# A change to a kernel

A Trainium2 kernel in raw Bass for eight cores. Each change is traced through the code before it is run; then its result is given, and at the end why.

## The inputs

From the reference program:

~~~python
kernel_name = 'mk_seq_postln_d1_jaxref_4096_555321'
def setup_inputs(seed: int = 0):
    np.random.seed(seed)
    _w = jnp.asarray
    def _L0_attn_setup():
        import jax, jax.numpy as jnp
        import numpy as np
        BLOCK_H = 32
        BLOCK_W = 32
        N_FEAT = 4096
        K_FEAT = 4096
        key = jax.random.key(seed)
        k1, k2, k3 = jax.random.split(key, 3)
        data = jax.random.normal(k1, (4, 1024, K_FEAT), dtype=jnp.float32)
        weight = jax.random.normal(k2, (N_FEAT, K_FEAT), dtype=jnp.float32) * 0.02
        nb, kb = (N_FEAT // BLOCK_H, K_FEAT // BLOCK_W)
        block_pattern = jax.random.randint(k3, (nb, kb), 0, 2, dtype=jnp.int32)
        mask = jnp.repeat(jnp.repeat(block_pattern, BLOCK_H, axis=0), BLOCK_W, axis=1)
        return {'data': data, 'weight': weight, 'mask': mask}
    _L0_attn_in = _L0_attn_setup()
    def _L0_ffn_setup():
        import jax, jax.numpy as jnp
        import numpy as np
        OUT, IN = (4096, 4096)
        PACKED = (OUT * IN + 1) // 2
        def _dequant_weight(weight_packed, scale, zero_point):
            low = (weight_packed & 15).astype(jnp.float32)
            high = (weight_packed >> 4 & 15).astype(jnp.float32)
            unpacked = jnp.stack([low, high], axis=1).reshape(-1)
            w = unpacked[:OUT * IN].reshape(OUT, IN)
            return (w - zero_point) * scale
        key = jax.random.key(seed)
        k1, k2, k3, k4, k5 = jax.random.split(key, 5)
        x = jax.random.normal(k1, (4, 2048, IN), dtype=jnp.float32)
        weight_packed = jax.random.randint(k2, (PACKED,), 0, 256, dtype=jnp.int32)
        scale = jax.random.uniform(k3, (OUT, 1), dtype=jnp.float32) * 0.01 + 0.0001
        zero_point = jax.random.uniform(k4, (OUT, 1), dtype=jnp.float32) * 8.0
        bias = jax.random.normal(k5, (OUT,), dtype=jnp.float32) * 0.02
        return {'x': x, 'weight_packed': weight_packed, 'scale': scale, 'zero_point': zero_point, 'bias': bias}
    _L0_ffn_in = _L0_ffn_setup()
    _d = {
        "L0_attn_data": _L0_attn_in["data"],
        "L0_attn_weight": _L0_attn_in["weight"],
        "L0_attn_mask": _L0_attn_in["mask"],
        "L0_ffn_weight_packed": _L0_ffn_in["weight_packed"],
        "L0_ffn_scale": _L0_ffn_in["scale"],
        "L0_ffn_zero_point": _L0_ffn_in["zero_point"],
        "L0_ffn_bias": _L0_ffn_in["bias"],
    }
    _x0 = _d["L0_attn_data"]
    _d["L0_attn_data"] = jax.random.normal(jax.random.fold_in(jax.random.key(seed), 1), (2, 4096, 4096), dtype=_x0.dtype)
    del _x0
    return _d
~~~

## The kernel

This version passes the check below.

~~~python
import numpy as np
from contextlib import ExitStack
import concourse.bass as bass
import concourse.mybir as mybir
from concourse.bass_utils import run_bass_kernel_spmd
F32 = mybir.dt.float32
BF16 = mybir.dt.bfloat16
I32 = mybir.dt.int32
AF = mybir.ActivationFunctionType
ALU = mybir.AluOpType
AX = mybir.AxisListType
N_CORES = 8
KAPPA = 0.5 ** 0.5
def build_program(D, SC):
    assert D == 4096 and SC == 1024
    C = 32
    HW = 512
    NV0 = 1
    NCG = 8
    NCH = 8
    nc = bass.Bass("TRN2", target_bir_lowering=False,
                   dynamic_dma_scratch_size=1024)
    t_xk = nc.dram_tensor("xk", [NCG, 128, 4 * SC], F32, kind="ExternalInput")
    t_w0 = nc.dram_tensor("w0", [NCG, 128, 512 * NV0], F32, kind="ExternalInput")
    t_w2 = nc.dram_tensor("w2", [4, 128, 1024], F32, kind="ExternalInput")
    t_w1 = nc.dram_tensor("w1", [C - NV0 - 1, 2, 128, 2048], F32, kind="ExternalInput")
    t_mk = nc.dram_tensor("mk", [C, 2, 128, 2048], I32, kind="ExternalInput")
    t_pk = nc.dram_tensor("pk", [NCH, 8, 64, 2048], I32, kind="ExternalInput")
    t_szb = nc.dram_tensor("szb", [NCH, 3 * HW], F32, kind="ExternalInput")
    t_sh = nc.dram_tensor("sh", [128, 1], I32, kind="ExternalInput")
    t_out = nc.dram_tensor("out", [SC, D], F32, kind="ExternalOutput")
    with ExitStack() as st_:
        E = st_.enter_context
        xbuf = E(nc.sbuf_tensor("xbuf", [128, 2 * C * HW], BF16))
        hbuf = E(nc.sbuf_tensor("hbuf", [128, 2 * C * HW], BF16))
        ring = E(nc.sbuf_tensor("ring", [128, 20480], F32))
        acc = E(nc.sbuf_tensor("acc", [128, 3072], F32))
        ones = E(nc.sbuf_tensor("ones", [128, 128], F32))
        invd = E(nc.sbuf_tensor("invd", [128, 1], F32))
        one1 = E(nc.sbuf_tensor("one1", [128, 1], F32))
        epsk = E(nc.sbuf_tensor("epsk", [128, 1], F32))
        bmr = E(nc.sbuf_tensor("bmr", [128, 2 * 2 * C], F32))
        bm = E(nc.sbuf_tensor("bm", [128, 4 * C], F32))
        shs = E(nc.sbuf_tensor("shs", [128, 1], I32))
        epsc = E(nc.sbuf_tensor("epsc", [128, 1], F32))
        mv1 = E(nc.sbuf_tensor("mv1", [128, 16], F32))
        nv1 = E(nc.sbuf_tensor("nv1", [128, 8], F32))
        rr1 = E(nc.sbuf_tensor("rr1", [128, 8], F32))
        esum = E(nc.sbuf_tensor("esum", [128, 8], F32))
        st2 = E(nc.sbuf_tensor("st2", [128, 128], F32))
        red2 = E(nc.sbuf_tensor("red2", [128, 16], F32))
        mv2 = E(nc.sbuf_tensor("mv2", [128, 16], F32))
        nv2 = E(nc.sbuf_tensor("nv2", [128, 8], F32))
        rr2 = E(nc.sbuf_tensor("rr2", [128, 8], F32))
        nm2 = E(nc.sbuf_tensor("nm2", [128, 8], F32))
        ring_bf = ring.bitcast(BF16)
        ring_i = ring.bitcast(I32)
        hst = hbuf.bitcast(F32)
        x_i = xbuf.bitcast(I32)
        x_f = xbuf.bitcast(F32)
        h_i = hbuf.bitcast(I32)
        ps = [E(nc.psum_tensor("ps%d" % i, [128, HW], F32)) for i in range(8)]
        RB_WM, RB_WR, RB_MR = 0, 32768, 57344
        def f32_at(byte, n):
            return ring[:, byte // 4: byte // 4 + n]
        def i32_at(byte, n):
            return ring_i[:, byte // 4: byte // 4 + n]
        def bf_at(byte, n):
            return ring_bf[:, byte // 2: byte // 2 + n]
        def wm_w(v, c):
            o = 4096 * (v % 4) + 128 * c
            return ring_bf[:, o: o + 128]
        def xt(h, c):
            o = C * HW * h + HW * c
            return xbuf[:, o: o + HW]
        def ht(h, v):
            o = C * HW * h + HW * v
            return hbuf[:, o: o + HW]
        def slab(v):
            return bf_at(RB_WR + 1024 * v, HW) if v < 24 else bf_at(1024 * (v - 24), HW)
        def slab4(k):
            return bf_at(RB_WR + 4096 * k, 4 * HW) if k < 6 else bf_at(4096 * (k - 6), 4 * HW)
        def hct(j, n):
            o = 2 * D * (j // 2) + 2 * HW * n + j % 2
            return bass.AP(xbuf, o, [[2 * C * HW, 128], [2, HW]])
        def x2_cols(j, c0, cn):
            o = 2 * D * (j // 2) + 2 * c0 + j % 2
            return bass.AP(xbuf, o, [[2 * C * HW, 128], [2, cn]])
        def h_tok(h, v, j):
            o = C * HW * h + HW * v + 256 * (j // 2) + j % 2
            return bass.AP(hbuf, o, [[2 * C * HW, 128], [2, 128]])
        def acc_tok(o, j):
            return bass.AP(acc, o + 256 * (j // 2) + j % 2, [[3072, 128], [2, 128]])
        def stg_at(k):
            return 24576 // 4 + 1024 * (k % 2)
        def tmp(t):
            return f32_at(8192 + 2048 * t, HW)
        def fout(j, half):
            b = RB_MR if j % 2 == 0 else 16384
            return f32_at(b + 8192 * half, 2048)
        def out_cols(j, c0, cn):
            return bass.AP(t_out, D * (256 * (j // 2) + j % 2) + c0, [[2 * D, 128], [1, cn]])
        def bcrow(n, r):
            o = 1536 * (n % 2) + HW * r
            return acc[:, o: o + HW]
        def acc_s(h):
            return acc[:, HW * h: HW * (h + 1)]
        def acc_q(h):
            return acc[:, SC + HW * h: SC + HW * (h + 1)]
        def acc_e(h):
            o = 2 * D * h + 3584
            return x_f[:, o: o + HW]
        def acc_e_tok(h, j):
            o = 2 * D * h + 3584 + 256 * (j // 2) + j % 2
            return bass.AP(x_f, o, [[C * HW, 128], [2, 128]])
        def sqb(i):
            return acc[:, 2 * SC + HW * (i % 2): 2 * SC + HW * (i % 2 + 1)]
        def ures(n, j):
            return f32_at(16384 + 2048 * (j % 4), HW) if n < NCH - 1 else tmp(2 + j % 2)
        def tslot(n, j):
            return j % 4 if n < NCH - 1 else j % 2
        def junk(t):
            return bf_at(8192 + 2048 * t, HW)
        def idx(v, h):
            if v < C - 4:
                return 2 * v + h
            return 2 * (C - 4) + 4 * h + (v - (C - 4))
        vh = sorted(((v, h) for v in range(C) for h in range(2)), key=lambda a: idx(*a))
        NWC = NCG + 4 + 2 * (C - NV0 - 1)
        def wchunk(v, j):
            return NCG + j if v == NV0 else NCG + 4 + 2 * (v - NV0 - 1) + j
        def w0_at(g):
            return RB_WR + 2048 * (g % 4)
        def w2_at(j):
            return RB_WR + 8192 + 4096 * j
        def wslot(v, j):
            return (2 * (v - NV0 - 1) + j) % 3
        def wturn(v, j):
            return (2 * (v - NV0 - 1) + j) // 3
        def bank1(v, h):
            return (2 * v + h) % 8
        BANK2 = (2, 4, 6, 1, 5, 7, 0, 3)
        def sem(name):
            return E(nc.semaphore(name))
        q_sh = sem("q_shift")
        q_x = [sem("q_x%d" % i) for i in range(4)]
        q_xl = [sem("q_x_last%d" % i) for i in range(2)]
        q_m = [sem("q_mask%d" % i) for i in range(3)]
        q_w0 = [sem("q_w_beside_x%d" % i) for i in range(4)]
        q_w2 = [sem("q_w_quarter%d" % i) for i in range(4)]
        q_w = [sem("q_w%d" % i) for i in range(3)]
        q_pk = [sem("q_packed%d" % i) for i in range(3)]
        q_bc = [sem("q_rows%d" % i) for i in range(2)]
        q_tr = [sem("q_token_order%d" % i) for i in range(2 * NCH)]
        q_out = [sem("q_out%d" % i) for i in range(4)]
        s_cst = sem("s_constants")
        s_az = sem("s_acc_zeroed")
        s_red = sem("s_mask_reduced")
        s_bm = sem("s_block_mask")
        s_xc = sem("s_x_cast")
        s_rt = sem("s_x_regrouped")
        s_wf = sem("s_w_masked")
        s_g1 = sem("s_gemm1")
        s_ev = sem("s_h_evicted")
        s_sq = sem("s_h_squared")
        s_as = sem("s_acc_sum")
        s_aq = sem("s_acc_squares")
        s_mb = sem("s_mean_bcast")
        s_st = sem("s_stats_columns")
        s_sc = sem("s_stats_scaled")
        s_nv = sem("s_negvar1")
        s_ln = sem("s_logvar1")
        s_r = sem("s_rstd1")
        s_cen = sem("s_h_centered")
        s_ea = sem("s_acc_centered")
        s_em = sem("s_centered_cols")
        s_es = sem("s_centered_sum")
        s_zs = sem("s_zero_scaled")
        s_tp = sem("s_h_blocks_turned")
        s_un = sem("s_unpacked")
        s_cast = sem("s_slab_cast")
        s_slab = sem("s_slab_free")
        s_g2 = sem("s_gemm2")
        s_a, s_b, s_c, s_x2 = sem("s_epi_scaled"), sem("s_epi_zero"), sem("s_epi_res"), sem("s_epi_x2")
        s_q2 = sem("s_squares2")
        s_red2, s_mv2, s_nv2 = sem("s_sums2"), sem("s_means2"), sem("s_negvar2")
        s_ln2, s_r2, s_nm2 = sem("s_logvar2"), sem("s_rstd2"), sem("s_shift2")
        s_fa, s_fv = sem("s_final_scalar"), sem("s_final_vector")
        blk = E(nc.Block())
        @blk.sync
        def _(e):
            def load_mask(i):
                if i >= 3:
                    e.wait_ge(s_red, i - 2)
                e.dma_start(out=i32_at(RB_MR + 8192 * (i % 3), 2048),
                            in_=t_mk.ap()[i // 2, i % 2]).then_inc(q_m[i % 3], 16)
            def load_x(g):
                if g >= 4:
                    e.wait_ge(s_xc, g - 3)
                if g < NCG - 1:
                    e.dma_start(out=hst[:, 4096 * (g % 4): 4096 * (g % 4 + 1)],
                                in_=t_xk.ap()[g]).then_inc(q_x[g % 4], 16)
                else:
                    for k in range(2):
                        o = 4096 * (g % 4) + 2048 * k
                        e.dma_start(out=hst[:, o: o + 2048],
                                    in_=t_xk.ap()[g][:, 2048 * k: 2048 * (k + 1)]
                                    ).then_inc(q_xl[k], 16)
            def load_w0(g):
                if g >= 4:
                    e.wait_ge(s_wf, g - 3)
                e.dma_start(out=f32_at(w0_at(g), 512), in_=t_w0.ap()[g]).then_inc(q_w0[g % 4], 16)
            def load_w_quarter(j):
                e.dma_start(out=f32_at(w2_at(j), 1024), in_=t_w2.ap()[j]).then_inc(q_w2[j], 16)
            def load_w(v, j):
                i = 2 * (v - NV0 - 1) + j
                e.wait_ge(s_wf, (NCG, NCG + 2, NCG + 4)[i] if i < 3 else NCG + 4 + i - 2)
                e.dma_start(out=f32_at(RB_WR + 8192 * (i % 3), 2048),
                            in_=t_w1.ap()[v - NV0 - 1, j]).then_inc(q_w[i % 3], 16)
            def load_rows(n):
                if n < 2:
                    e.wait_ge(s_st, 2)
                    e.wait_ge(s_mb, 2)
                    e.wait_ge(s_aq, 2 * C)
                else:
                    e.wait_ge(s_x2, 8 * (n - 1))
                e.dma_start(out=acc[:, 1536 * (n % 2): 1536 * (n % 2 + 1)],
                            in_=bass.AP(t_szb, 1536 * n, [[0, 128], [1, 1536]])
                            ).then_inc(q_bc[n % 2], 16)
            def move_h(n, h):
                k = 2 * n + h
                e.wait_ge(s_tp, k + 1)
                if n >= 7:
                    e.wait_ge(s_em, h + 1)
                o = stg_at(k)
                for a in range(4):
                    for b in range(4):
                        e.dma_start(
                            out=x_i[32 * b: 32 * b + 32, 2 * D * h: 2 * D * (h + 1)].rearrange(
                                "p (u n a w) -> p u n a w", u=2, n=NCH, a=4)[:, :, n, a, :],
                            in_=ring_i[32 * a: 32 * a + 32, o: o + 1024].rearrange(
                                "p (u b w) -> p u b w", u=2, b=4)[:, :, b, :]
                            ).then_inc(q_tr[k], 16)
            e.dma_start(out=shs[:], in_=t_sh.ap()).then_inc(q_sh, 16)
            for i in range(2 * NV0):
                load_mask(i)
            for g in range(NCG):
                if g == NCG - 1:
                    load_mask(2 * NV0)
                    load_mask(2 * NV0 + 1)
                load_x(g)
                load_w0(g)
            for j in range(4):
                load_w_quarter(j)
            for v in range(NV0 + 1, C):
                load_mask(2 * v)
                load_mask(2 * v + 1)
                load_w(v, 0)
                load_w(v, 1)
            load_rows(0)
            load_rows(1)
            move_h(0, 0)
            move_h(0, 1)
            for n in range(1, NCH):
                if n >= 2:
                    load_rows(n)
                move_h(n, 0)
                move_h(n, 1)
            for j in range(7):
                for half in range(2):
                    e.wait_ge(s_fv if half == 0 else s_fa, j + 1)
                    e.dma_start(out=out_cols(j, 2048 * half, 2048),
                                in_=fout(j, half)).then_inc(q_out[2 * (j % 2) + half], 16)
            for q in range(2):
                e.wait_ge(s_fv, 8 + q)
                e.dma_start(out=out_cols(7, 1024 * q, 1024),
                            in_=fout(7, 0)[:, 1024 * q: 1024 * (q + 1)]).then_inc(q_out[2], 16)
            for i in range(4):
                e.wait_ge(q_out[i], 64 if i < 2 else 80)
        @blk.gpsimd
        def _(e):
            e.memset(acc[:, 0: 2 * SC], 0.0).then_inc(s_az, 1)
            e.wait_ge(s_az, 1)
            def add_stats(i):
                v, h = vh[i]
                e.wait_ge(s_ev, i + 1)
                if v > 0:
                    e.wait_ge(s_as, idx(v - 1, h) + 1)
                e.tensor_tensor(acc_s(h), acc_s(h), ht(h, v), ALU.add).then_inc(s_as, 1)
                e.wait_ge(s_sq, i + 1)
                if v > 0:
                    e.wait_ge(s_aq, idx(v - 1, h) + 1)
                e.tensor_tensor(acc_q(h), acc_q(h), sqb(i), ALU.add).then_inc(s_aq, 1)
            def add_centered(h, v):
                e.wait_ge(s_cen, C * h + v + 1)
                if v == 1:
                    e.wait_ge(s_g1, 60 + 4 * h)
                    e.tensor_tensor(acc_e(h), ht(h, 0), ht(h, 1), ALU.add).then_inc(s_ea, 1)
                else:
                    e.wait_ge(s_ea, (C - 1) * h + v - 1)
                    e.tensor_tensor(acc_e(h), acc_e(h), ht(h, v), ALU.add).then_inc(s_ea, 1)
            def scale_zero(n):
                e.wait_ge(q_bc[n % 2], 16 * (n // 2 + 1))
                e.tensor_tensor(bcrow(n, 1), bcrow(n, 1), bcrow(n, 0), ALU.mult).then_inc(s_zs, 1)
            for i in range(2 * C - 4):
                add_stats(i)
            cuts = (1, 6, 11, 12, C)
            for t in range(4):
                add_stats(2 * C - 4 + t)
                for v in range(cuts[t], cuts[t + 1]):
                    add_centered(0, v)
            scale_zero(0)
            for v in range(1, C):
                add_centered(1, v)
            for n in range(1, NCH):
                scale_zero(n)
        @blk.vector
        def _(e):
            def reduce_mask(i):
                e.wait_ge(q_m[i % 3], 16 * (i // 3 + 1))
                src = i32_at(RB_MR + 8192 * (i % 3), 2048).rearrange("p (b n) -> p b n", b=2)
                e.tensor_reduce(bmr[:, 2 * i: 2 * i + 2], src, AX.X, ALU.add).then_inc(s_red, 1)
                e.wait_ge(s_red, i + 1)
                e.tensor_scalar(bm[:, 2 * i: 2 * i + 2], bmr[:, 2 * i: 2 * i + 2],
                                0.0, None, ALU.is_gt).then_inc(s_bm, 1)
            def cast_x(g):
                e.wait_ge(q_x[g % 4], 16 * (g // 4 + 1))
                dst = bass.AP(xbuf, 4 * g * HW,
                              [[2 * C * HW, 128], [HW, 4], [C * HW, 2], [1, HW]])
                src = hst[:, 4096 * (g % 4): 4096 * (g % 4 + 1)].rearrange(
                    "p (c h s) -> p c h s", h=2, s=HW)
                e.tensor_copy(dst, src).then_inc(s_xc, 1)
            def cast_x_last(k):
                e.wait_ge(q_xl[k], 16)
                dst = bass.AP(xbuf, (4 * (NCG - 1) + 2 * k) * HW,
                              [[2 * C * HW, 128], [HW, 2], [C * HW, 2], [1, HW]])
                o = 4096 * ((NCG - 1) % 4) + 2048 * k
                src = hst[:, o: o + 2048].rearrange("p (c h s) -> p c h s", h=2, s=HW)
                e.tensor_copy(dst, src).then_inc(s_xc, 1)
            def regroup_x(h, q):
                e.wait_ge(s_xc, NCG + 1)
                o = C * HW // 2 * h + 64 * q
                pat = [[C * HW, 128], [1, 64], [HW // 2, C]]
                e.transpose(bass.AP(h_i, o, pat), bass.AP(x_i, o, pat)).then_inc(s_rt, 1)
            def evict(i):
                v, h = vh[i]
                e.wait_ge(s_g1, i + 1)
                e.wait_ge(s_rt, 4 * h + 4)
                e.tensor_tensor(ht(h, v), ps[bank1(v, h)][:, 0:HW], ht(h, v),
                                ALU.add).then_inc(s_ev, 1)
            def unpack(n, k):
                i = 8 * n + k
                e.wait_ge(q_pk[i % 3], 16 * (i // 3 + 1))
                t = i32_at(RB_MR + 8192 * (i % 3), 2048)
                e.tensor_scalar(t, t, shs[:, 0:1], 15, ALU.logical_shift_right,
                                ALU.bitwise_and).then_inc(s_un, 1)
            def center(h, v):
                e.wait_ge(s_mb, h + 1)
                m = ps[3 * h][:, 0:HW]
                if v == 0:
                    e.wait_ge(s_as, 60 + 4 * h)
                    e.wait_ge(s_sq, 60 + 4 * h)
                e.scalar_tensor_tensor(ht(h, v), ht(h, v), KAPPA, m, ALU.mult,
                                       ALU.subtract).then_inc(s_cen, 1)
            def turn_h(n, h):
                k = 2 * n + h
                e.wait_ge(s_cen, C * h + 4 * n + 4)
                if k < 2:
                    e.wait_ge(s_g1, 2 * C)
                else:
                    e.wait_ge(q_tr[k - 2], 256)
                e.transpose(bass.AP(ring_i, stg_at(k), [[20480, 128], [32, 4], [128, 8], [1, 32]]),
                            bass.AP(h_i, C * HW // 2 * h + HW // 2 * 4 * n,
                                    [[C * HW, 128], [256, 4], [32, 8], [1, 32]])
                            ).then_inc(s_tp, 1)
            def stats1(h):
                b = ps[2] if h == 0 else ps[5]
                e.wait_ge(s_st, h + 1)
                e.tensor_copy(mv1[:, 8 * h: 8 * h + 8], b[:, 0:8]).then_inc(s_sc, 1)
                e.wait_ge(s_sc, 3 * h + 1)
                e.tensor_tensor(nv1[:, 4 * h: 4 * h + 4], mv1[:, 8 * h: 8 * h + 4],
                                mv1[:, 8 * h: 8 * h + 4], ALU.mult).then_inc(s_sc, 1)
                e.wait_ge(s_sc, 3 * h + 2)
                e.tensor_tensor(nv1[:, 4 * h: 4 * h + 4], nv1[:, 4 * h: 4 * h + 4],
                                mv1[:, 8 * h + 4: 8 * h + 8], ALU.subtract).then_inc(s_sc, 1)
            def centered_sum(h):
                e.wait_ge(s_em, h + 1)
                b = ps[BANK2[4 * h]]
                e.tensor_copy(esum[:, 4 * h: 4 * h + 4], b[:, 0:4]).then_inc(s_es, 1)
            def epi_scale(n, j):
                i = 8 * n + j
                e.wait_ge(s_g2, i + 1)
                e.wait_ge(q_bc[n % 2], 16 * (n // 2 + 1))
                e.wait_ge(s_r, j // 4 + 1)
                if n == NCH - 1:
                    e.wait_ge(s_q2, 8 * n if j < 2 else i - 1)
                elif i >= 4:
                    e.wait_ge(s_q2, i - 3)
                e.scalar_tensor_tensor(tmp(tslot(n, j)), ps[BANK2[j]][:, 0:HW], rr1[:, j: j + 1],
                                       bcrow(n, 0), ALU.mult, ALU.mult).then_inc(s_a, 1)
            def epi_zero(n, j):
                i = 8 * n + j
                if n == NCH - 1 and j < 2:
                    e.wait_ge(s_q2, 8 * n)
                elif n == NCH - 1:
                    e.wait_ge(s_x2, i - 1)
                elif i >= 4:
                    e.wait_ge(s_x2, i - 3)
                e.wait_ge(s_es, j // 4 + 1)
                e.wait_ge(s_zs, n + 1)
                e.wait_ge(q_tr[2 * n + j // 4], 256)
                e.scalar_tensor_tensor(ures(n, j), bcrow(n, 1), esum[:, j: j + 1], hct(j, n),
                                       ALU.mult, ALU.subtract, reverse1=True).then_inc(s_b, 1)
            def epi_res(n, j):
                e.wait_ge(s_b, 8 * n + j + 1)
                e.wait_ge(s_r, j // 4 + 1)
                e.scalar_tensor_tensor(ures(n, j), ures(n, j), rr1[:, j: j + 1], bcrow(n, 2),
                                       ALU.mult, ALU.add).then_inc(s_c, 1)
            def epi_x2(n, j):
                e.wait_ge(s_a, 8 * n + j + 1)
                e.wait_ge(s_c, 8 * n + j + 1)
                e.scalar_tensor_tensor(hct(j, n), tmp(tslot(n, j)), 1.0, ures(n, j),
                                       ALU.mult, ALU.add,
                                       accum_out=st2[:, 16 * j + n: 16 * j + n + 1]
                                       ).then_inc(s_x2, 1)
            def scale_group(n, g):
                for j in range(4 * g, 4 * g + 4):
                    epi_scale(n, j)
            def residual_group(n, g):
                for j in range(4 * g, 4 * g + 4):
                    epi_zero(n, j)
                for j in range(4 * g, 4 * g + 4):
                    epi_res(n, j)
            def x2_group(n, g):
                for j in range(4 * g, 4 * g + 4):
                    epi_x2(n, j)
            def stats2(j):
                e.wait_ge(s_q2, 8 * 7 + j + 1)
                e.wait_ge(s_x2, 8 * 7 + j + 1)
                e.tensor_reduce(red2[:, 2 * j: 2 * j + 2],
                                st2[:, 16 * j: 16 * j + 16].rearrange("p (k n) -> p k n", k=2),
                                AX.X, ALU.add).then_inc(s_red2, 1)
                e.wait_ge(s_red2, j + 1)
                e.tensor_scalar(mv2[:, 2 * j: 2 * j + 2], red2[:, 2 * j: 2 * j + 2],
                                -1.0 / D, None, ALU.mult).then_inc(s_mv2, 1)
                e.wait_ge(s_mv2, j + 1)
                e.scalar_tensor_tensor(nv2[:, j: j + 1], mv2[:, 2 * j: 2 * j + 1],
                                       mv2[:, 2 * j: 2 * j + 1], mv2[:, 2 * j + 1: 2 * j + 2],
                                       ALU.mult, ALU.add).then_inc(s_nv2, 1)
            def finish_cols(j, c0, cn):
                e.wait_ge(s_r2, j + 1)
                if j == 0:
                    e.wait_ge(s_cast, 64)
                if j >= 2:
                    e.wait_ge(q_out[2 * (j % 2)], 16 * (j // 2))
                e.tensor_scalar(fout(j, 0)[:, c0: c0 + cn], x2_cols(j, c0, cn),
                                mv2[:, 2 * j: 2 * j + 1], rr2[:, j: j + 1],
                                ALU.add, ALU.mult).then_inc(s_fv, 1)
            e.memset(ones[:], KAPPA / D).then_inc(s_cst, 1)
            e.memset(invd[:], 1.0 / D).then_inc(s_cst, 1)
            e.memset(one1[:], 1.0).then_inc(s_cst, 1)
            e.memset(epsk[:], 1e-5 * KAPPA * KAPPA).then_inc(s_cst, 1)
            e.memset(epsc[:], 1e-5).then_inc(s_cst, 1)
            for i in range(2 * NV0):
                reduce_mask(i)
            for g in range(NCG):
                if g == NCG - 1:
                    reduce_mask(2)
                    reduce_mask(3)
                    cast_x_last(0)
                    cast_x_last(1)
                else:
                    cast_x(g)
            regroup_x(0, 0)
            regroup_x(0, 1)
            reduce_mask(4)
            reduce_mask(5)
            regroup_x(0, 2)
            regroup_x(0, 3)
            reduce_mask(6)
            reduce_mask(7)
            evict(0)
            regroup_x(1, 0)
            regroup_x(1, 1)
            reduce_mask(8)
            reduce_mask(9)
            regroup_x(1, 2)
            regroup_x(1, 3)
            evict(1)
            reduce_mask(10)
            reduce_mask(11)
            evict(2)
            evict(3)
            evict(4)
            evict(5)
            for u in range(1, C - 4):
                if u > 2:
                    evict(2 * u)
                if u + 5 < C:
                    reduce_mask(2 * (u + 5))
                if u > 2:
                    evict(2 * u + 1)
                if u + 5 < C:
                    reduce_mask(2 * (u + 5) + 1)
            e.wait_ge(q_sh, 16)
            evict(56)
            evict(57)
            unpack(0, 0)
            evict(58)
            unpack(0, 1)
            unpack(0, 2)
            evict(59)
            unpack(0, 3)
            unpack(0, 4)
            unpack(0, 5)
            evict(60)
            for v in range(9):
                center(0, v)
            evict(61)
            unpack(0, 6)
            unpack(0, 7)
            for v in range(9, 18):
                center(0, v)
            evict(62)
            stats1(0)
            for v in range(18, 27):
                center(0, v)
            evict(63)
            for v in range(27, C):
                center(0, v)
            for v in range(C):
                if v == 16:
                    stats1(1)
                center(1, v)
            turn_h(0, 0)
            turn_h(0, 1)
            for n in range(NCH - 1):
                if n > 0:
                    scale_group(n - 1, 1)
                if n == 1:
                    centered_sum(1)
                    residual_group(0, 1)
                    x2_group(0, 1)
                unpack(n + 1, 0)
                unpack(n + 1, 1)
                unpack(n + 1, 2)
                if n > 1:
                    x2_group(n - 1, 1)
                if n > 0:
                    residual_group(n, 0)
                scale_group(n, 0)
                unpack(n + 1, 3)
                if n == 0:
                    centered_sum(0)
                    residual_group(0, 0)
                unpack(n + 1, 4)
                x2_group(n, 0)
                turn_h(n + 1, 0)
                turn_h(n + 1, 1)
                if n > 0:
                    residual_group(n, 1)
                unpack(n + 1, 5)
                unpack(n + 1, 6)
                unpack(n + 1, 7)
            n = NCH - 1
            scale_group(n - 1, 1)
            x2_group(n - 1, 1)
            epi_zero(n, 0)
            epi_res(n, 0)
            for j in range(8):
                epi_scale(n, j)
                epi_x2(n, j)
                if j < 7:
                    epi_zero(n, j + 1)
                stats2(j)
                if j < 7:
                    epi_res(n, j + 1)
                    finish_cols(j, 0, 2048)
            finish_cols(7, 0, 1024)
            finish_cols(7, 1024, 1024)
        @blk.scalar
        def _(e):
            def mask_w0(cg):
                e.wait_ge(q_w0[cg % 4], 16 * (cg // 4 + 1))
                e.wait_ge(s_bm, 2)
                for b in range(4):
                    src = f32_at(w0_at(cg) + 512 * b, 128).rearrange("p (c n) -> p c n", n=32)
                    dst = bass.AP(ring_bf, 512 * cg + 32 * b, [[40960, 128], [128, 4], [1, 32]])
                    i = e.mul(dst, src, bm[:, b: b + 1])
                i.then_inc(s_wf, 1)
            def mask_quarter(j):
                e.wait_ge(s_bm, 4)
                e.wait_ge(q_w2[j], 16)
                for b in range(4):
                    src = f32_at(w2_at(j) + 1024 * b, 256).rearrange("p (c n) -> p c n", n=32)
                    dst = bass.AP(ring_bf, 4096 + 1024 * j + 32 * b, [[40960, 128], [128, 8], [1, 32]])
                    i = e.mul(dst, src, bm[:, 4 + b: 5 + b])
                i.then_inc(s_wf, 1)
            def mask_w(v):
                if v >= 4:
                    e.wait_ge(s_g1, 2 * (v - 4) + 2)
                e.wait_ge(s_bm, 2 * v + 2)
                for j in range(2):
                    s = wslot(v, j)
                    e.wait_ge(q_w[s], 16 * (wturn(v, j) + 1))
                    for b in range(4):
                        src = f32_at(RB_WR + 8192 * s + 2048 * b, 512
                                     ).rearrange("p (c n) -> p c n", n=32)
                        dst = bass.AP(ring_bf, 4096 * (v % 4) + 2048 * j + 32 * b,
                                      [[40960, 128], [128, 16], [1, 32]])
                        i = e.mul(dst, src, bm[:, 4 * v + b: 4 * v + b + 1])
                    i.then_inc(s_wf, 1)
            def square(i):
                v, h = vh[i]
                e.wait_ge(s_ev, i + 1)
                if i >= 2:
                    e.wait_ge(s_aq, i - 1)
                e.activation(sqb(i), ht(h, v), AF.Square).then_inc(s_sq, 1)
            def load_packed(i):
                if i < 3:
                    e.wait_ge(s_red, 2 * C)
                else:
                    e.wait_ge(s_cast, i - 2)
                e.dma_start(out=i32_at(RB_MR + 8192 * (i % 3), 2048),
                            in_=bass.AP(t_pk, i * 64 * 2048,
                                        [[2048, 64], [0, 2], [1, 2048]])
                            ).then_inc(q_pk[i % 3], 16)
            def cast(n, k):
                i = 8 * n + k
                e.wait_ge(s_un, i + 1)
                if n == 0:
                    e.wait_ge(s_wf, NWC)
                    if k >= 6:
                        e.wait_ge(s_g1, 61)
                elif k < 7:
                    e.wait_ge(s_slab, 7 * (n - 1) + k + 1)
                else:
                    e.wait_ge(s_g2, 8 * n)
                e.copy(slab4(k), i32_at(RB_MR + 8192 * (i % 3), 2048)).then_inc(s_cast, 1)
                if i + 3 < 8 * NCH:
                    load_packed(i + 3)
            def rstd1(h):
                e.wait_ge(s_sc, 3 * h + 3)
                e.activation(nv1[:, 4 * h: 4 * h + 4], nv1[:, 4 * h: 4 * h + 4], AF.Ln,
                             bias=epsk[:], scale=-KAPPA * KAPPA).then_inc(s_ln, 1)
                e.wait_ge(s_ln, h + 1)
                e.activation(rr1[:, 4 * h: 4 * h + 4], nv1[:, 4 * h: 4 * h + 4], AF.Exp,
                             scale=-0.5).then_inc(s_r, 1)
            def square2(n, j):
                e.wait_ge(s_x2, 8 * n + j + 1)
                e.activation(junk(tslot(n, j)), hct(j, n), AF.Square,
                             accum_out=st2[:, 16 * j + 8 + n: 16 * j + 9 + n]).then_inc(s_q2, 1)
            e.wait_ge(s_cst, 5)
            for cg in range(NCG):
                mask_w0(cg)
            for j in range(4):
                mask_quarter(j)
            for v in range(NV0 + 1, 5):
                mask_w(v)
            for u in range(C - 5):
                square(2 * u)
                square(2 * u + 1)
                if u + 5 < C:
                    mask_w(u + 5)
            for i in range(3):
                load_packed(i)
            square(54)
            square(55)
            square(56)
            square(57)
            cast(0, 0)
            square(58)
            cast(0, 1)
            cast(0, 2)
            square(59)
            for k in range(3, 6):
                cast(0, k)
            square(60)
            square(61)
            cast(0, 6)
            cast(0, 7)
            square(62)
            rstd1(0)
            square(63)
            rstd1(1)
            for n in range(NCH - 1):
                if n > 0:
                    for t in range(4):
                        square2(n - 1, 4 + t)
                for k in range(5):
                    cast(n + 1, k)
                for t in range(4):
                    square2(n, t)
                for k in range(5, 8):
                    cast(n + 1, k)
            for t in range(4):
                square2(NCH - 2, 4 + t)
            def rstd2(j):
                e.wait_ge(s_nv2, j + 1)
                e.activation(nv2[:, j: j + 1], nv2[:, j: j + 1], AF.Ln,
                             bias=epsc[:], scale=-1.0).then_inc(s_ln2, 1)
                e.wait_ge(s_ln2, j + 1)
                e.activation(rr2[:, j: j + 1], nv2[:, j: j + 1], AF.Exp,
                             scale=-0.5).then_inc(s_r2, 1)
                e.wait_ge(s_r2, j + 1)
                e.mul(nm2[:, j: j + 1], rr2[:, j: j + 1],
                      mv2[:, 2 * j: 2 * j + 1]).then_inc(s_nm2, 1)
            def finish_half(j, c0, cn):
                e.wait_ge(s_nm2, j + 1)
                if j == 1:
                    e.wait_ge(q_tr[14], 256)
                    e.wait_ge(q_tr[15], 256)
                if j >= 2:
                    e.wait_ge(q_out[2 * (j % 2) + 1], 16 * (j // 2))
                e.activation(fout(j, 1)[:, c0: c0 + cn], x2_cols(j, 2048 + c0, cn), AF.Identity,
                             bias=nm2[:, j: j + 1], scale=rr2[:, j: j + 1]).then_inc(s_fa, 1)
            for j in range(8):
                square2(NCH - 1, j)
                rstd2(j)
                if j < 7:
                    finish_half(j, 0, 2048)
            finish_half(7, 0, 1024)
            finish_half(7, 1024, 1024)
            for q in range(2):
                e.wait_ge(s_fa, 8 + q)
                e.dma_start(out=out_cols(7, 2048 + 1024 * q, 1024),
                            in_=fout(7, 1)[:, 1024 * q: 1024 * (q + 1)]).then_inc(q_out[3], 16)
        @blk.tensor
        def _(e):
            def g1(v, c, h):
                i = e.matmul(ps[bank1(v, h)][:, 0:HW], wm_w(v, c), xt(h, c),
                             start=(c == 0), stop=(c == C - 1), skip_group_check=True)
                if c == C - 1:
                    i.then_inc(s_g1, 1)
            def run1(v, h):
                if v >= 4:
                    e.wait_ge(s_ev, idx(v - 4, h) + 1)
                for c in range(C):
                    if h == 0:
                        nc_ = 8 if v == NV0 else 16
                        if c % nc_ == 0:
                            e.wait_ge(s_wf, wchunk(v, c // nc_) + 1)
                    g1(v, c, h)
            def mean_bcast(h):
                e.wait_ge(s_as, 60 + 4 * h)
                e.matmul(ps[3 * h][:, 0:HW], ones[:], acc_s(h), start=True, stop=True,
                         skip_group_check=True).then_inc(s_mb, 1)
            def stat_cols(h):
                b = ps[2] if h == 0 else ps[5]
                e.wait_ge(s_aq, 60 + 4 * h)
                for k in range(2):
                    for j in range(4):
                        i = e.matmul(b[:, 4 * k + j: 4 * k + j + 1],
                                     acc_tok(SC * k + HW * h, j),
                                     invd[:, 0:1], start=True, stop=True,
                                     skip_group_check=True)
                i.then_inc(s_st, 1)
            def sum_cols(h):
                b = ps[BANK2[4 * h]]
                e.wait_ge(s_ea, (C - 1) * (h + 1))
                e.wait_ge(s_a, 4 * h + 1)
                for j in range(4):
                    i = e.matmul(b[:, j: j + 1], acc_e_tok(h, j),
                                 one1[:], start=True, stop=True, skip_group_check=True)
                i.then_inc(s_em, 1)
            def g2(n, j, v):
                h = j // 4
                i = e.matmul(ps[BANK2[j]][:, 0:HW], h_tok(h, v, j % 4), slab(v),
                             start=(v == 0), stop=(v == C - 1), skip_group_check=True)
                if v == C - 1:
                    i.then_inc(s_g2, 1)
                return i
            e.wait_ge(s_cst, 5)
            for cg in range(NCG):
                e.wait_ge(s_xc, cg + 1)
                e.wait_ge(s_wf, cg + 1)
                if cg < NCG - 1:
                    for c in range(4 * cg, 4 * cg + 4):
                        for v in range(NV0):
                            for h in range(2):
                                g1(v, c, h)
                else:
                    for c in range(4 * cg, 4 * cg + 2):
                        for h in range(2):
                            g1(0, c, h)
                    e.wait_ge(s_xc, NCG + 1)
                    for h in range(2):
                        for c in range(4 * cg + 2, 4 * cg + 4):
                            g1(0, c, h)
            for i in range(2 * NV0, 61):
                run1(*vh[i])
            mean_bcast(0)
            run1(*vh[61])
            stat_cols(0)
            run1(*vh[62])
            run1(*vh[63])
            for n in range(NCH - 1):
                for g in range(2):
                    for v in range(C):
                        if g == 0 and v % 4 == 0:
                            e.wait_ge(s_cast, 8 * n + v // 4 + 1)
                        if n == 0:
                            e.wait_ge(s_cen, C * g + v + 1)
                        for t in range(4):
                            j = 4 * g + t
                            if v == 0:
                                if n > 0:
                                    e.wait_ge(s_a, 8 * (n - 1) + j + 1)
                                    if n == 1 and t == 0:
                                        e.wait_ge(s_es, g + 1)
                                elif g == 0:
                                    e.wait_ge(s_sc, 1)
                                    e.wait_ge(s_ev, 61)
                                else:
                                    e.wait_ge(s_sc, 4)
                                    e.wait_ge(s_ev, 64)
                                    if t == 3:
                                        e.wait_ge(s_cen, 2 * C)
                            i = g2(n, j, v)
                        if g == 1 and v % 4 == 3 and v < C - 1:
                            i.then_inc(s_slab, 1)
                        if n == 0 and g == 0 and v == 5:
                            mean_bcast(1)
                        if n == 0 and g == 0 and v == 9:
                            stat_cols(1)
                        if n == 0 and g == 1 and v == 8:
                            sum_cols(0)
                        if n == 1 and g == 0 and v == 30:
                            sum_cols(1)
            n = NCH - 1
            for j in range(8):
                e.wait_ge(s_a, 8 * (n - 1) + j + 1)
                for v in range(C):
                    if j == 0 and v % 4 == 0:
                        e.wait_ge(s_cast, 8 * n + v // 4 + 1)
                    g2(n, j, v)
    return nc
def host_prepare(D, SC, x, W, mask, packed, scale, zp, bias, n_cores):
    C = 32
    p = np.arange(128)
    kbp = 4 * (p % 32) + p // 32
    w5 = W.reshape(32, 4, 32, 128, 32)[:, :, :, kbp, :]
    w0 = np.ascontiguousarray(
        w5[0:1].reshape(1, 4, 32, 128, 8, 4).transpose(4, 3, 0, 1, 5, 2)).reshape(8, 128, 512)
    w1 = np.ascontiguousarray(
        w5[2:].reshape(30, 4, 32, 128, 2, 16).transpose(0, 4, 3, 1, 5, 2)).reshape(30, 2, 128, 2048)
    w2 = np.ascontiguousarray(
        w5[1].reshape(4, 32, 128, 4, 8).transpose(3, 2, 0, 4, 1)).reshape(4, 128, 1024)
    m5 = mask.astype(np.int32, copy=False).reshape(32, 2, 2, 32, 128, 32)[:, :, :, :, kbp, :]
    mk = np.ascontiguousarray(m5.transpose(0, 1, 4, 2, 5, 3)).reshape(32, 2, 128, 2048)
    pk = np.ascontiguousarray(
        packed.reshape(8, 4, 4, 32, 8, 4, 64).transpose(0, 4, 6, 5, 2, 1, 3)
    ).reshape(8, 8, 64, 2048)
    szb = np.ascontiguousarray(
        np.stack([scale.reshape(-1), zp.reshape(-1), bias.reshape(-1)]).reshape(3, 8, 4, 4, 32).transpose(1, 0, 3, 2, 4)
    ).reshape(8, 1536).astype(np.float32, copy=False)
    sh = np.ascontiguousarray(((np.arange(128) % 2) * 4).astype(np.int32).reshape(128, 1))
    shared = dict(w0=w0, w2=w2, w1=w1, mk=mk, pk=pk, szb=szb, sh=sh)
    in_maps = []
    for cix in range(n_cores):
        xT = x[SC * cix: SC * (cix + 1)].T
        m = dict(shared)
        m["xk"] = np.ascontiguousarray(
            xT.reshape(128, 8, 4, SC)[kbp].transpose(1, 0, 2, 3)).reshape(8, 128, 4 * SC)
        in_maps.append(m)
    return in_maps
def kernel(L0_attn_data, L0_attn_weight, L0_attn_mask, L0_ffn_weight_packed,
           L0_ffn_scale, L0_ffn_zero_point, L0_ffn_bias):
    D = L0_attn_weight.shape[0]
    B, S, _ = L0_attn_data.shape
    SC = B * S // N_CORES
    x = np.ascontiguousarray(np.asarray(L0_attn_data, dtype=np.float32).reshape(B * S, D))
    in_maps = host_prepare(
        D, SC, x, np.asarray(L0_attn_weight, np.float32),
        np.asarray(L0_attn_mask), np.asarray(L0_ffn_weight_packed, np.int32),
        np.asarray(L0_ffn_scale, np.float32), np.asarray(L0_ffn_zero_point, np.float32),
        np.asarray(L0_ffn_bias, np.float32), N_CORES)
    nc = build_program(D, SC)
    res = run_bass_kernel_spmd(nc, in_maps, core_ids=list(range(N_CORES)))
    out = np.concatenate([np.asarray(res.results[c]["out"]) for c in range(N_CORES)], axis=0)
    out = out.reshape(B * S, 8, 4, 4, 32).transpose(0, 1, 3, 2, 4)
    return np.ascontiguousarray(out).reshape(B, S, D)
~~~

## The check

Each version is built for the chip and then run in the instruction-level simulator with its race detector on. The run must end, and the outputs must be finite and agree with the reference within bounds. A version can fail by a data race, a semaphore race, a deadlock, NaN or inf, wrong values, a read of memory that it has not written, or a refusal by the build. The simulator fills memory that was never written with NaN and refuses most reads of bytes that still belong to an earlier tile. The race detector takes semaphore waits and drains, with what follows from them, as order. Queue order serves between TensorE's matmuls and transposes, except in the row-tile case below; on another engine it does not order a compute instruction's write after an earlier compute instruction's read, whatever the distance. It also counts as data races, when nothing orders them, two engines on one PSUM bank and 32-partition quadrant, reads included; two matmuls from different row tiles of one tiling mode into one bank and quadrant; and two Pool instructions in which different Q7 cores both read or both write the same 16 partitions, the cores being counted from each operand's start partition. A wait on an engine's compute instruction covers its earlier compute instructions. Most reads of SBUF or PSUM bytes last written under another tensor's name are refused, padding included.

## Change 1, to the kernel above

~~~diff
--- before.py
+++ after.py
@@ -43,7 +43,6 @@
         bm = E(nc.sbuf_tensor("bm", [128, 4 * C], F32))
         shs = E(nc.sbuf_tensor("shs", [128, 1], I32))
         epsc = E(nc.sbuf_tensor("epsc", [128, 1], F32))
-        mv1 = E(nc.sbuf_tensor("mv1", [128, 16], F32))
         nv1 = E(nc.sbuf_tensor("nv1", [128, 8], F32))
         rr1 = E(nc.sbuf_tensor("rr1", [128, 8], F32))
         esum = E(nc.sbuf_tensor("esum", [128, 8], F32))
@@ -167,8 +166,9 @@
         s_aq = sem("s_acc_squares")
         s_mb = sem("s_mean_bcast")
         s_st = sem("s_stats_columns")
-        s_sc = sem("s_stats_scaled")
-        s_nv = sem("s_negvar1")
+        s_mc = sem("s_mean_copied")
+        s_ms = sem("s_mean_squared")
+        s_va = sem("s_acc_variance")
         s_ln = sem("s_logvar1")
         s_r = sem("s_rstd1")
         s_cen = sem("s_h_centered")
@@ -291,6 +291,10 @@
                 if v > 0:
                     e.wait_ge(s_aq, idx(v - 1, h) + 1)
                 e.tensor_tensor(acc_q(h), acc_q(h), sqb(i), ALU.add).then_inc(s_aq, 1)
+            def take_mean_square(h):
+                e.wait_ge(s_ms, h + 1)
+                e.wait_ge(s_aq, 60 + 4 * h)
+                e.tensor_tensor(acc_q(h), acc_q(h), acc_s(h), ALU.subtract).then_inc(s_va, 1)
             def add_centered(h, v):
                 e.wait_ge(s_cen, C * h + v + 1)
                 if v == 1:
@@ -307,8 +311,12 @@
             cuts = (1, 6, 11, 12, C)
             for t in range(4):
                 add_stats(2 * C - 4 + t)
+                if t == 1:
+                    take_mean_square(0)
                 for v in range(cuts[t], cuts[t + 1]):
                     add_centered(0, v)
+                    if v == 20:
+                        take_mean_square(1)
             scale_zero(0)
             for v in range(1, C):
                 add_centered(1, v)
@@ -373,16 +381,10 @@
                             bass.AP(h_i, C * HW // 2 * h + HW // 2 * 4 * n,
                                     [[C * HW, 128], [256, 4], [32, 8], [1, 32]])
                             ).then_inc(s_tp, 1)
-            def stats1(h):
-                b = ps[2] if h == 0 else ps[5]
-                e.wait_ge(s_st, h + 1)
-                e.tensor_copy(mv1[:, 8 * h: 8 * h + 8], b[:, 0:8]).then_inc(s_sc, 1)
-                e.wait_ge(s_sc, 3 * h + 1)
-                e.tensor_tensor(nv1[:, 4 * h: 4 * h + 4], mv1[:, 8 * h: 8 * h + 4],
-                                mv1[:, 8 * h: 8 * h + 4], ALU.mult).then_inc(s_sc, 1)
-                e.wait_ge(s_sc, 3 * h + 2)
-                e.tensor_tensor(nv1[:, 4 * h: 4 * h + 4], nv1[:, 4 * h: 4 * h + 4],
-                                mv1[:, 8 * h + 4: 8 * h + 8], ALU.subtract).then_inc(s_sc, 1)
+            def copy_mean(h):
+                e.wait_ge(s_mb, h + 1)
+                e.tensor_scalar(acc_s(h), ps[3 * h][:, 0:HW], 1.0 / KAPPA, None,
+                                ALU.mult).then_inc(s_mc, 1)
             def centered_sum(h):
                 e.wait_ge(s_em, h + 1)
                 b = ps[BANK2[4 * h]]
@@ -522,15 +524,15 @@
             for v in range(9, 18):
                 center(0, v)
             evict(62)
-            stats1(0)
+            copy_mean(0)
             for v in range(18, 27):
                 center(0, v)
             evict(63)
             for v in range(27, C):
                 center(0, v)
             for v in range(C):
-                if v == 16:
-                    stats1(1)
+                if v == 2:
+                    copy_mean(1)
                 center(1, v)
             turn_h(0, 0)
             turn_h(0, 1)
@@ -640,12 +642,16 @@
                 if i + 3 < 8 * NCH:
                     load_packed(i + 3)
             def rstd1(h):
-                e.wait_ge(s_sc, 3 * h + 3)
-                e.activation(nv1[:, 4 * h: 4 * h + 4], nv1[:, 4 * h: 4 * h + 4], AF.Ln,
-                             bias=epsk[:], scale=-KAPPA * KAPPA).then_inc(s_ln, 1)
+                e.wait_ge(s_st, h + 1)
+                e.activation(nv1[:, 4 * h: 4 * h + 4], ps[5][:, 4 * h: 4 * h + 4], AF.Ln,
+                             bias=epsk[:], scale=KAPPA * KAPPA).then_inc(s_ln, 1)
                 e.wait_ge(s_ln, h + 1)
                 e.activation(rr1[:, 4 * h: 4 * h + 4], nv1[:, 4 * h: 4 * h + 4], AF.Exp,
                              scale=-0.5).then_inc(s_r, 1)
+            def square_mean(h):
+                e.wait_ge(s_mc, h + 1)
+                e.activation(acc_s(h), acc_s(h), AF.Square,
+                             scale=(D / 128.0) ** 0.5).then_inc(s_ms, 1)
             def square2(n, j):
                 e.wait_ge(s_x2, 8 * n + j + 1)
                 e.activation(junk(tslot(n, j)), hct(j, n), AF.Square,
@@ -680,8 +686,10 @@
             cast(0, 6)
             cast(0, 7)
             square(62)
+            square(63)
+            square_mean(0)
+            square_mean(1)
             rstd1(0)
-            square(63)
             rstd1(1)
             for n in range(NCH - 1):
                 if n > 0:
@@ -746,14 +754,13 @@
                 e.matmul(ps[3 * h][:, 0:HW], ones[:], acc_s(h), start=True, stop=True,
                          skip_group_check=True).then_inc(s_mb, 1)
             def stat_cols(h):
-                b = ps[2] if h == 0 else ps[5]
-                e.wait_ge(s_aq, 60 + 4 * h)
-                for k in range(2):
-                    for j in range(4):
-                        i = e.matmul(b[:, 4 * k + j: 4 * k + j + 1],
-                                     acc_tok(SC * k + HW * h, j),
-                                     invd[:, 0:1], start=True, stop=True,
-                                     skip_group_check=True)
+                e.wait_ge(s_va, h + 1)
+                e.wait_ge(s_ev, 63)
+                for j in range(4):
+                    i = e.matmul(ps[5][:, 4 * h + j: 4 * h + j + 1],
+                                 acc_tok(SC + HW * h, j),
+                                 invd[:, 0:1], start=True, stop=True,
+                                 skip_group_check=True)
                 i.then_inc(s_st, 1)
             def sum_cols(h):
                 b = ps[BANK2[4 * h]]
@@ -791,7 +798,6 @@
                 run1(*vh[i])
             mean_bcast(0)
             run1(*vh[61])
-            stat_cols(0)
             run1(*vh[62])
             run1(*vh[63])
             for n in range(NCH - 1):
@@ -809,10 +815,9 @@
                                     if n == 1 and t == 0:
                                         e.wait_ge(s_es, g + 1)
                                 elif g == 0:
-                                    e.wait_ge(s_sc, 1)
                                     e.wait_ge(s_ev, 61)
                                 else:
-                                    e.wait_ge(s_sc, 4)
+                                    e.wait_ge(s_ln, 2)
                                     e.wait_ge(s_ev, 64)
                                     if t == 3:
                                         e.wait_ge(s_cen, 2 * C)
@@ -821,7 +826,9 @@
                             i.then_inc(s_slab, 1)
                         if n == 0 and g == 0 and v == 5:
                             mean_bcast(1)
-                        if n == 0 and g == 0 and v == 9:
+                        if n == 0 and g == 0 and v == 12:
+                            stat_cols(0)
+                        if n == 0 and g == 0 and v == 24:
                             stat_cols(1)
                         if n == 0 and g == 1 and v == 8:
                             sum_cols(0)
~~~

### Trace

1. Hunks in order.
   - `mv1` goes. `s_sc` and `s_nv` go; `s_mc`, `s_ms`, `s_va` come.
   - Pool gains `take_mean_square(h)`: acc_q minus acc_s, at t == 1 and, in the centred sums, after v == 20.
   - Vector's `stats1` becomes `copy_mean(h)`: ps[0] or ps[3] into acc_s(h), before center(0,18) and before center(1,2).
   - Scalar's `rstd1` reads ps[5][:, 4h:4h+4] directly; `square_mean` is new; square(63) moves ahead of both square_mean calls and both rstd1 calls.
   - TensorE's `stat_cols` does four columns in ps[5], at g2 n=0, g=0, v=12 and v=24.
   - The second GEMM's group 0 loses `s_sc 1`; group 1 swaps `s_sc 4` for `s_ln 2`.

2. Removed names. `mv1` was used only in `stats1`. `s_sc` was waited on in `rstd1`, in `stats1` and in the two g2 branches, all replaced; `s_nv` had no user. No stale name is left behind.

3. Arithmetic. `ones` holds KAPPA/D, so ps[3h] holds KAPPA times the token mean on every partition. `copy_mean` multiplies by 1/KAPPA, giving m. `square_mean` has scale sqrt(32), giving 32 m². Pool forms q - 32 m² on each of 128 partitions; the column matmul with invd = 1/4096 gives sum(q)/4096 - 128·32·m²/4096 = E[h²] - m². `Ln` takes KAPPA²·var + 1e-5·KAPPA², with scale now positive. This agrees with the old formula, in which nv1 was the negated variance.

4. Does overwriting acc_s(0) cut off a reader or an adder? mean_bcast(0) waits `s_as, 60`, which covers all h = 0 additions, and `copy_mean` waits `s_mb, h + 1`, which follows the matmul's read. For h = 1, s_as 64 and s_mb 2 do the same. `square_mean` waits `s_mc`, Pool waits `s_ms`, and stat_cols waits `s_va`. The acc_s and acc_q chain is ordered by that sequence of semaphores.

5. Can the queues deadlock? Pool stops after add_stats(61) at take_mean_square(0), which needs s_ms 1, hence Scalar past square(63). square(63) waits s_ev 64 and `s_aq, i - 1` = 62. add_stats(0..61) gives s_aq exactly 62 before the stop, so it passes. evict(63) needs s_g1 64; run1(vh[63]) needs s_ev idx(27,1)+1 = 56. Vector reaches evict(63) through centers 0..26 and copy_mean(0), which need s_mb 1, s_as 60 and s_sq 60, all available. cast(0,6) needs unpack(0,6), which follows evict(61), and precedes square(62). No cycle here.

6. The second half: take_mean_square(1) needs s_ms 2, hence copy_mean(1), placed after center(1,1), which needs s_mb 2. mean_bcast(1) sits at v == 5 of g2 and needs s_as 64, given by add_stats(63) at t = 3, before the stop at v == 20. TensorE reaches v = 5 with s_cen 6, s_cast 2 and s_ev 61. At v = 12 it waits s_va 1, at v = 24 s_va 2; Pool needs s_cen up to 21, which Vector gives without help from TensorE past v = 5. Then s_ln 2 for group 1 needs s_st 2, already issued. All counts can be met.

7. Who else holds ps[5]? bank1(30,1) = 61 % 8 = 5, and (30,1) is index 62, so evict(62) is the last reader: `e.wait_ge(s_ev, 63)` covers it. Group 0 of g2 uses banks 2, 4, 6, 1; bank 5 is BANK2[4], first written in group 1 after `s_ln, 2`, which means both Ln reads are complete. Bank 2 no longer carries statistics, and s_ev 61 covers group 0's evictions (bank 1 is index 60).

8. Formerly the two halves had separate banks, ps[2] and ps[5]. Now both share ps[5]. Is rstd1(0)'s read of columns 0:4 ordered against stat_cols(1)'s write of columns 4:8? The reader is Scalar:
   `e.wait_ge(s_st, h + 1)` with h = 0, so s_st 1, then `AF.Ln` from `ps[5][:, 0:4]`, incrementing s_ln to 1.
   The writer is TensorE at v = 24: `e.wait_ge(s_va, 2)`, `e.wait_ge(s_ev, 63)`, then four matmuls into `ps[5][:, 4:8]`, the last incrementing s_st to 2.

9. An order write-after-read would need TensorE to have waited on something after rstd1(0). s_va 2 comes from Pool after s_ms 2, which is square_mean(1). Scalar's order is square(63), square_mean(0), square_mean(1), rstd1(0), rstd1(1); so s_ms 2 precedes rstd1(0) and says nothing of it. s_cast 7 at v = 24 is cast(0,6), earlier still. s_cen and s_ev come from Vector, which at that stage has waited on no s_ln or s_r; epi_scale's s_r wait comes after g2. `s_ln, 2` is waited on only in group 1, after v = 24 of group 0.

10. The other direction: read after write would need rstd1(0) to wait for s_st 2. It waits for 1, which stat_cols(0) meets at v = 12. Hence neither direction is ordered. In time they also lie close: square_mean(1) releases both rstd1(0) and, through one Pool subtraction, stat_cols(1).

11. Do disjoint columns save it? The Trainium skill's PSUM page says a TensorE write and a ScalarE read in one bank × quadrant collide at disjoint columns too, and that guarding must go by bank. Both accesses span all 128 partitions, so all four quadrants. The check counts this as a data race, reads included.

12. Remaining places. rstd1(1) waits s_st 2, so it follows all writes. Starting a new column group with start=True clears bits, not data, so columns 0:4 keep their values. load_rows waits `s_st, 2`, which transitively follows Pool's and Scalar's uses of acc. `rstd1` reading PSUM from ScalarE is legal, as is Pool on SBUF acc. square(63) uses sqb(1), still guarded by s_aq 62.

13. Weighing: the values are right and no wait is stuck. The one fault is the unordered pair in bank 5, rstd1(0)'s Ln read against stat_cols(1)'s matmuls; it is absent from the semaphores on every schedule. The forecast is a data race, as a PSUM bank conflict.

Verdict before the run: it fails with a data race (chance of passing: 6 in 100).

### Result

The version failed with a data race.

~~~text
PsumBankConflict: PSUM bank conflict (core 0): PE WRITE(ps5) and the earlier Activation READ(ps5) both use PSUM bank 5, partitions 0-31, and nothing orders them: the earlier instruction is Activation instruction #374 and engine PE is only synchronized with Activation instructions through #373.
Prior Instruction I-3823 : ACT Activation out=[dt.float32@nv1_set:[[8, 128], [1, 4]]] in=[dt.float32@ps5_set:[[512, 128], [1, 4]], dt.float32@epsk_set:[[1, 128], [1, 1]], 0.5000000000000001, 0] func=ActivationFunctionType.Ln  update:S[s_logvar1]++1
Current Instruction I-6647 :  PE Matmult out=[dt.float32@ps5_set+4:[[512, 128], [1, 1]]] in=[dt.float32@invd_set:[[1, 128], [1, 1]], dt.float32@acc_set+1536:[[3072, 128], [2, 128]]] start_tensor_calc=True stop_tensor_calc=True tile_size=(128, 128) tile_position=(0, 0) 
~~~

## Trying a fix

Steps 8 to 10 found this: Activation #374 (I-3823, `rstd1(0)`'s `AF.Ln`) reads ps5, and PE I-6647, writing ps5 column 4, is `stat_cols(1)`'s first matmul. PE is synchronized only through #373. The repair makes that write wait for `s_ln` 1.

~~~diff
--- before.py
+++ after.py
@@ -756,4 +756,6 @@
             def stat_cols(h):
                 e.wait_ge(s_va, h + 1)
+                if h == 1:
+                    e.wait_ge(s_ln, 1)
                 e.wait_ge(s_ev, 63)
                 for j in range(4):
~~~

`s_ln` reaches 1 when the first Ln has read bank 5, so all four later matmuls follow it. The new risk is a cycle, but that Ln needs only `s_st` 1, given at v = 12, and Scalar work that precedes `s_ms` 2, already implied by `s_va` 2. The second Ln needs `s_st` 2, so its increment comes after this wait. A second hidden fault in the acc reuse is the remaining risk, and looks small. Chance of passing: 93 in 100.

The patched version passed the check.

The pass confirms that the added wait is met without a deadlock and that the check found no second fault; the patched version was not run on a chip. The patch cures the fault and keeps the change whole. It gives up any overlap of the first Ln with `stat_cols(1)` and the TensorE work queued behind it. Another place to mend is the bank: `ps[7]` for the second half, with `s_ev` 64 awaited, not run.

## Why change 1 failed

The deciding rule is that a TensorE write and a ScalarE read of one PSUM bank and quadrant need an order between them even at disjoint columns. The check states it, and so does the Trainium skill's PSUM page. Before the change `ps[2] if h == 0 else ps[5]` kept the halves in separate banks. By that page an overlap in time on a chip raises `PSUM_COLLISION` and can corrupt the read.

The trace in hindsight. Steps 8 to 10 decided it and hold; the message bears out step 9.

Recounted and right: s_aq 62, s_ev 56 for vh[63], s_cast 7 at v=24, s_cen 21, index 62 in bank 5, 128·32/4096 = 1.

Step 10's "lie close" in time was a guess and is not needed. The patched version's pass supports steps 3 to 6, since it keeps all the arithmetic and the place of every call.

To carry over. When statistics that had a PSUM bank each are merged into one bank, check every pair of accesses by two different engines that share the bank and a 32-partition quadrant, reads and disjoint columns included, and find the wait that orders the pair.
